# A change to a kernel

A Trainium2 kernel in Tile for eight cores. Each change is traced through the code before it is run; then its result is given, and at the end why.

## The inputs

From the reference program:

~~~python
kernel_name = 'mk_sandwich_d1_jaxref_r8_631e5f'
~~~

The reference program's inputs, by name, type and shape, before any split over the cores:

~~~text
L0_attn_x: bfloat16 [4, 512, 256]
L0_attn_Wq1: bfloat16 [256, 128]
L0_attn_Wq2: bfloat16 [128, 512]
L0_attn_Wk1: bfloat16 [256, 128]
L0_attn_Wk2: bfloat16 [128, 512]
L0_attn_Wv: bfloat16 [256, 512]
L0_attn_Wo: bfloat16 [512, 256]
L0_attn_norm_w: bfloat16 [512]
L0_ffn_W1: bfloat16 [6, 1024, 256]
L0_ffn_B1: bfloat16 [6, 1024]
L0_ffn_W2: bfloat16 [6, 256, 1024]
L0_ffn_B2: bfloat16 [6, 256]
L0_ffn_LN_G: bfloat16 [5, 256]
L0_ffn_LN_B: bfloat16 [5, 256]
~~~

## The kernel

This version passes the check below.

~~~python
import numpy as np
import concourse.bass as bass
from concourse import mybir
from concourse.masks import make_identity
AF = mybir.ActivationFunctionType
ALU = mybir.AluOpType
BF = mybir.dt.bfloat16
F32 = mybir.dt.float32
CORES = ("core_a", "core_b", "hbm")
HALO = 96
NT = HALO + 256
D = 256
NB = 6
def input_shard_spec():
    return {
        "L0_attn_x": (("core_a", "core_b"), None, None),
        "L0_ffn_W1": (None, CORES, None),
        "L0_ffn_W2": (None, None, CORES),
        "L0_ffn_B1": (None, CORES),
    }
PW = 514
def kernel(tc, ins, outs):
    nc = tc.nc
    groups = [list(range(8))]
    x = ins["L0_attn_x"]
    out = outs[0]
    mask_src = nc.inline_tensor(
        np.concatenate([np.zeros((128, 1)), np.ones((128, 1))]).astype(np.float32), name="halo_mask")
    with (
        tc.sbuf_pool(name="const", bufs=1) as cp,
        tc.sbuf_pool(name="work", bufs=2) as wp,
        tc.psum_pool(name="ps", bufs=2) as pp,
    ):
        def ph(name="h"):
            return pp.tile([128, 2, 512], F32, tag="h", name=name)
        def py(name="y"):
            return pp.tile([128, 512], F32, tag="y", name=name)
        def pt(dtype=F32, name="t"):
            return pp.tile([128, 512 if dtype == F32 else 1024], dtype, tag="t", name=name)
        half = nc.sync.partition_id() % 2
        x_sb = cp.tile([128, 2, D], BF, name="x_sb")
        x_h = cp.tile([128, D], BF, name="x_h")
        mask = cp.tile([128, 1], F32, name="mask")
        w1s = cp.tile([128, NB, D], BF, name="w1s")
        w2s = cp.tile([128, 2, NB, 128], BF, name="w2s")
        wk1 = cp.tile([128, 2, 128], BF, name="wk1")
        wq1 = cp.tile([128, 2, 128], BF, name="wq1")
        wk2 = cp.tile([128, 512], BF, name="wk2")
        wq2 = cp.tile([128, 512], BF, name="wq2")
        wv = cp.tile([128, 2, 512], BF, name="wv")
        wo = cp.tile([128, 4, D], BF, name="wo")
        prm = cp.tile([32, 128], BF, name="prm")
        bbc = cp.tile([128, 5 * D], BF, name="bbc")
        brow = cp.tile([128, NB * D], BF, name="brow")
        nc.vector.memset(prm[:], 0.0)
        nc.vector.memset(brow[:].bitcast(F32), 0.0)
        nc.sync.dma_start(out=x_sb[:], in_=x[0, bass.ds(half * 256, 256), :].rearrange("(t p) d -> p t d", p=128))
        nc.sync.dma_start(out=x_h[0:HALO, :], in_=x[0, bass.ds(half * (256 - HALO), HALO), :])
        nc.sync.dma_start(out=mask[:], in_=mask_src[bass.ds(half * 128, 128), :])
        nc.scalar.dma_start(out=wk1[:], in_=ins["L0_attn_Wk1"].rearrange("(c p) m -> p c m", p=128))
        nc.scalar.dma_start(out=wk2[:], in_=ins["L0_attn_Wk2"][:, :])
        nc.scalar.dma_start(out=prm[6:16, :], in_=ins["L0_ffn_LN_G"].rearrange("n (r p) -> (n r) p", p=128))
        nc.scalar.dma_start(out=prm[16:20, :], in_=ins["L0_attn_norm_w"].rearrange("(r p) -> r p", p=128))
        nc.scalar.dma_start(out=prm[0:6, :], in_=ins["L0_ffn_B1"][:, :])
        nc.sync.dma_start(out=wv[:], in_=ins["L0_attn_Wv"].rearrange("(c p) m -> p c m", p=128))
        nc.sync.dma_start(out=wq1[:], in_=ins["L0_attn_Wq1"].rearrange("(c p) m -> p c m", p=128))
        nc.sync.dma_start(out=wq2[:], in_=ins["L0_attn_Wq2"][:, :])
        nc.sync.dma_start(out=w1s[:], in_=ins["L0_ffn_W1"].rearrange("n h d -> h n d"))
        for c in range(2):
            nc.sync.dma_start(out=w2s[:, c], in_=ins["L0_ffn_W2"][:, c * 128:(c + 1) * 128, :].rearrange("n d h -> d n h"))
        nc.sync.dma_start(out=bbc[:], in_=ins["L0_ffn_LN_B"].rearrange("(o n) d -> o (n d)", o=1).partition_broadcast(128))
        nc.sync.dma_start(out=brow[0:1, :], in_=ins["L0_ffn_B2"].rearrange("(o n) d -> o (n d)", o=1))
        nc.sync.dma_start(out=brow[1:2, D:], in_=ins["L0_ffn_LN_B"].rearrange("(o n) d -> o (n d)", o=1))
        nc.sync.dma_start(out=wo[:], in_=ins["L0_attn_Wo"].rearrange("(c p) m -> p c m", p=128))
        ident = cp.tile([128, 128], BF, name="ident")
        make_identity(nc, ident[:])
        nhalf = cp.tile([128, 1], F32, name="nhalf")
        nc.gpsimd.memset(nhalf[:], -0.5)
        quarter = cp.tile([128, 1], F32, name="quarter")
        nc.gpsimd.memset(quarter[:], 0.25)
        hlf = cp.tile([128, 1], F32, name="hlf")
        nc.gpsimd.memset(hlf[:], 0.5)
        ones2 = cp.tile([128, 128], BF, name="ones2")
        nc.gpsimd.memset(ones2[:], 0.0)
        nc.gpsimd.memset(ones2[0:2, :], 1.0)
        warm = cp.tile([128, 1], F32, name="warm")
        nc.scalar.activation(warm[:], hlf[:], AF.Silu)
        stats = []
        for k in range(4):
            st = cp.tile([128, 9], F32, name=f"st{k}")
            nc.gpsimd.memset(st[:, 6:8], 0.0)
            nc.gpsimd.memset(st[:, 8:9], 256 * 1e-5)
            stats.append(st)
        scount = [0]
        def rpow(v, rows=128):
            r = wp.tile([128, 1], F32, name="rstd", bufs=4)
            nc.gpsimd.tensor_tensor(r[0:rows], v, nhalf[0:rows], op=ALU.pow)
            return r
        def stats_of(src, rows=128, eps=True):
            st = stats[scount[0] % 4]
            scount[0] += 1
            mv = wp.tile([128, 2], F32, name="mv", bufs=4)
            nc.vector.bn_stats(st[0:rows, 0:6], src)
            nc.vector.bn_aggr(mv[0:rows], st[0:rows, 0:9 if eps else 6])
            return mv
        def normed(src, rows=128, msk=None):
            mv = stats_of(src, rows)
            r = rpow(mv[0:rows, 1:2], rows)
            xc = wp.tile([128, D], BF, name="xc", bufs=3)
            nc.vector.tensor_scalar(xc[0:rows], src, mv[0:rows, 0:1], None, op0=ALU.subtract)
            xn = wp.tile([128, D], BF, name="xn", bufs=3)
            if msk is None:
                nc.vector.tensor_scalar(xn[0:rows], xc[0:rows], r[0:rows], None, op0=ALU.mult)
            else:
                nc.vector.tensor_scalar(xn[0:rows], xc[0:rows], r[0:rows], msk, op0=ALU.mult, op1=ALU.mult)
            return xn
        def transposed(xn, rows=128):
            p = pt(BF, name="xTp")
            for c in range(2):
                nc.tensor.transpose(p[:, c * 128:c * 128 + rows], xn[0:rows, c * 128:(c + 1) * 128], ident[0:rows, 0:rows])
            return p
        xnT = cp.tile([128, 2, NT], BF, name="xnT")
        tiles = [(x_sb[:, 0], 128, HALO, None), (x_sb[:, 1], 128, HALO + 128, None), (x_h, HALO, 0, mask)]
        for j, (src, rows, col, msk) in enumerate(tiles):
            xn = normed(src[0:rows, :], rows, None if msk is None else msk[0:rows])
            p = transposed(xn, rows)
            nc.scalar.copy(xnT[:, :, col:col + rows], p[:, 0:256].rearrange("p (c t) -> p c t", c=2)[:, :, 0:rows])
        k1T = cp.tile([128, NT], BF, name="k1T")
        q1T = cp.tile([128, 256], BF, name="q1T")
        p = py(name="k1p")
        for c in range(2):
            nc.tensor.matmul(p[:, 0:NT], wk1[:, c], xnT[:, c, :], start=c == 0, stop=c == 1)
        nc.vector.tensor_copy(k1T[:], p[:, 0:NT])
        p = py(name="q1p")
        for c in range(2):
            nc.tensor.matmul(p[:, 0:256], wq1[:, c], xnT[:, c, HALO:NT], start=c == 0, stop=c == 1)
        nc.vector.tensor_copy(q1T[:], p[:, 0:256])
        pc = cp.tile([128, 32], F32, name="pc")
        gd = cp.tile([128, 10, 128], BF, name="gd")
        negw = cp.tile([128, 4], F32, name="negw")
        wos = cp.tile([128, 4, D], BF, name="wos")
        def params():
            p = pt(BF, name="pT")
            nc.tensor.transpose(p[:, 0:32], prm[:], ident[0:32, 0:32])
            nc.vector.tensor_copy(pc[:], p[:, 0:32])
            nc.vector.tensor_scalar(negw[:], pc[:, 16:20], -0.5, None, op0=ALU.mult)
        mineT = cp.tile([128, NB, PW], BF, name="mineT")
        pieces = [(0, 1), (1, 1), (2, 2), (4, 2)]
        every = [cp.tile([128, 8, n * PW], BF, name=f"every{i}") for i, n in pieces]
        def w_of(i):
            for (s, n), e in zip(pieces, every):
                if s <= i < s + n:
                    return e[:, :, (i - s) * PW:(i - s + 1) * PW]
        def prep(i):
            p = pt(BF, name="wT")
            for c in range(2):
                nc.tensor.transpose(p[:, c * 128:(c + 1) * 128], w1s[:, i, c * 128:(c + 1) * 128], ident[:])
            for c in range(2):
                nc.tensor.transpose(p[:, 256 + c * 128:256 + (c + 1) * 128], w2s[:, c, i, :], ident[:])
            bias = mineT[:, i, 512:514].bitcast(F32)
            if i == 0:
                nc.scalar.copy(mineT[:, i, 0:512], p[:, 0:512])
                nc.vector.tensor_copy(bias, pc[:, 0:1])
            else:
                nc.scalar.copy(mineT[:, i, 256:512], p[:, 256:512])
                for c in range(2):
                    g = pc[:, 4 + i * 2 + c:5 + i * 2 + c]
                    nc.vector.tensor_scalar(mineT[:, i, c * 128:(c + 1) * 128], p[:, c * 128:(c + 1) * 128], g, None, op0=ALU.mult)
                junk = wp.tile([128, D], BF, name="junkb")
                nc.vector.tensor_tensor_reduce(junk[:], w1s[:, i, :], bbc[:, (i - 1) * D:i * D], op0=ALU.mult, op1=ALU.add,
                                               scale=1.0, scalar=pc[:, i:i + 1], accum_out=bias)
                for c in range(2):
                    g = pc[:, 4 + i * 2 + c:5 + i * 2 + c]
                    nc.vector.tensor_scalar(gd[:, (i - 1) * 2 + c], ident[:], g, None, op0=ALU.mult)
        def send(cc, k):
            s, n = pieces[k]
            cc.remote_dma_broadcast_einops(
                every[k][:].bitcast(F32), mineT[:, s:s + n, :].rearrange("p n f -> p (n f)").bitcast(F32), remote_sem=cc.sems[k],
                repeat="R p f -> S p R f")
        oT = cp.tile([128, 4, 256], BF, name="oT")
        def att_c(c):
            cs = slice(c * 128, (c + 1) * 128)
            kv_ps = ph(name="kvp")
            nc.tensor.matmul(kv_ps[:, 0, 0:NT], wk2[:, cs], k1T[:], start=True, stop=True)
            for e in range(2):
                nc.tensor.matmul(kv_ps[:, 1, 0:NT], wv[:, e, cs], xnT[:, e, :], start=e == 0, stop=e == 1)
            q_ps = py(name="qp")
            nc.tensor.matmul(q_ps[:, 0:256], wq2[:, cs], q1T[:], start=True, stop=True)
            f = wp.tile([128, NT], F32, name="f")
            f2 = wp.tile([128, NT], F32, name="f2")
            a = wp.tile([128, NT], F32, name="a")
            kv = wp.tile([128, NT], F32, name="kv")
            h = wp.tile([128, NT], BF, name="hscan")
            q = wp.tile([128, 256], BF, name="q")
            nc.scalar.activation(f[:], kv_ps[:, 0, 0:NT], AF.Tanh, scale=0.5)
            nc.scalar.activation(f2[:], f[:], AF.Tanh, scale=0.25, bias=quarter[:])
            if c % 2:
                nc.vector.tensor_scalar(a[:], f2[:], 0.5, 0.5, op0=ALU.mult, op1=ALU.add)
            else:
                nc.scalar.activation(a[:], f2[:], AF.Identity, scale=0.5, bias=hlf[:])
            nc.scalar.activation(q[:], q_ps[:, 0:256], AF.Silu)
            nc.vector.scalar_tensor_tensor(kv[:], f2[:], 1.0, kv_ps[:, 1, 0:NT], op0=ALU.subtract, op1=ALU.mult)
            nc.vector.tensor_tensor_scan(h[:], a[:], kv[:], 0.0, op0=ALU.mult, op1=ALU.add)
            eng = nc.vector if c == 3 else nc.gpsimd
            eng.tensor_tensor(oT[:, c, :], q[:], h[:, HALO:NT], op=ALU.mult)
        with tc.collective(replica_groups=groups, shared_outs=[e[:] for e in every], sems=4) as cc:
            params()
            prep(0)
            send(cc, 0)
            prep(1)
            send(cc, 1)
            for c in range(4):
                att_c(c)
            prep(2)
            prep(3)
            send(cc, 2)
            prep(4)
            prep(5)
            send(cc, 3)
            for k in range(4):
                cc.wait_inc(cc.sems[k], 16, acquire=[every[k][:]])
        for c in range(4):
            nc.vector.tensor_scalar(wos[:, c], wo[:, c], negw[:, c:c + 1], None, op0=ALU.mult)
        x1 = [None, None]
        xT = [None, None]
        def to_xT(j, xn):
            p = transposed(xn)
            t = wp.tile([128, 2, 128], BF, name="xT", bufs=4)
            nc.vector.tensor_copy(t[:].rearrange("p c t -> p (c t)"), p[:, 0:256])
            xT[j] = t
        def attn_out(j):
            js = slice(j * 128, (j + 1) * 128)
            p = py(name="att")
            for c in range(4):
                nc.tensor.matmul(p[:, 0:256], oT[:, c, js], wos[:, c], start=c == 0, stop=c == 3)
            g = pt(name="gram")
            for c in range(4):
                nc.tensor.matmul(g[:, 0:128], oT[:, c, js], oT[:, c, js], start=c == 0, stop=c == 3)
            mv = stats_of(p[:, 0:256], eps=False)
            junk = wp.tile([128, 128], F32, name="junk")
            ms = wp.tile([128, 1], F32, name="ms")
            nc.vector.tensor_tensor_reduce(junk[:], g[:, 0:128], ident[:], op0=ALU.mult, op1=ALU.add,
                                           scale=1.0, scalar=2048e-6, accum_out=ms[:])
            v2 = wp.tile([128, 1], F32, name="v2")
            nc.vector.scalar_tensor_tensor(v2[:], ms[:], 1e-5 / 2048, mv[:, 1:2], op0=ALU.mult, op1=ALU.add)
            r = rpow(v2[:])
            z = wp.tile([128, D], F32, name="z")
            nc.vector.tensor_scalar(z[:], p[:, 0:256], mv[:, 0:1], None, op0=ALU.subtract)
            xo = cp.tile([128, D], F32, name=f"x1_{j}")
            nc.vector.scalar_tensor_tensor(xo[:], z[:], r[:], x_sb[:, j], op0=ALU.mult, op1=ALU.add)
            x1[j] = xo
            return normed(xo[:])
        o_mine = cp.tile([128, 2, D], BF, name="o_mine")
        o_all = [cp.tile([128, 8, D], BF, name=f"o_all{j}") for j in range(2)]
        def final(j, y):
            mv = stats_of(y[:, 0:256])
            r = rpow(mv[:, 1:2])
            z = wp.tile([128, D], F32, name="z")
            nc.vector.tensor_scalar(z[:], y[:, 0:256], mv[:, 0:1], None, op0=ALU.subtract)
            nc.vector.scalar_tensor_tensor(o_mine[:, j], z[:], r[:], x1[j][:], op0=ALU.mult, op1=ALU.add)
        xn0 = attn_out(0)
        to_xT(0, xn0)
        pend = attn_out(1)
        E = mybir.EngineType
        with tc.manual_schedule(engines={E.PE, E.Activation, E.DVE}):
            for s in range(2 * NB):
                i, j = s // 2, s % 2
                w = w_of(i)
                hp = ph(name="hp")
                hv = hp[:].rearrange("p b (c t) -> p (b c) t", c=4)
                t = xT[j]
                hT = wp.tile([128, 8, 128], BF, name="hT")
                for r in range(8):
                    for c in range(2):
                        nc.tensor.matmul(hv[:, r], w[:, r, c * 128:(c + 1) * 128], t[:, c], start=c == 0, stop=c == 1)
                for r in range(8):
                    nc.scalar.activation(hT[:, r], hv[:, r], AF.Gelu, bias=w[:, r, 512:514].bitcast(F32))
                y = py(name="yf")
                nc.tensor.matmul(y[:, 0:256], ones2[:], brow[:, i * D:(i + 1) * D], start=True, stop=False)
                for c in range(2):
                    nc.tensor.matmul(y[:, c * 128:(c + 1) * 128], t[:, c], ident[:] if i == 0 else gd[:, (i - 1) * 2 + c],
                                     start=False, stop=False)
                for r in range(8):
                    nc.tensor.matmul(y[:, 0:256], hT[:, r], w[:, r, 256:512], start=False, stop=r == 7)
                    if r == 4 and pend is not None:
                        to_xT(1 - j, pend)
                        pend = None
                if i < NB - 1:
                    pend = normed(y[:, 0:256])
                else:
                    final(j, y)
        with tc.collective(replica_groups=groups, shared_outs=[o[:] for o in o_all], sems=2) as cc:
            for j in range(2):
                cc.remote_dma_broadcast_einops(o_all[j][:], o_mine[:, j], remote_sem=cc.sems[j], repeat="R p f -> S p R f")
            for j in range(2):
                cc.wait_inc(cc.sems[j], 16, acquire=[o_all[j][:]])
        ov = out.rearrange("b (h t p) d -> t p (b h) d", t=2, p=128)
        for j in range(2):
            nc.sync.dma_start(out=ov[j], in_=o_all[j][:])
~~~

## The check

Each version is built for the chip and then run in the instruction-level simulator with its race detector on. The run must end, and the outputs must be finite and agree with the reference within bounds. A version can fail by a data race, a semaphore race, a deadlock, NaN or inf, wrong values, a read of memory that it has not written, or a refusal by the build. The simulator fills memory that was never written with NaN and refuses most reads of bytes that still belong to an earlier tile. Tile gives a tile its slot at its first write; tiles of one tag take their slots in the order in which the code first writes them, while other ready work may be reordered; a deadlock over slots is found when the kernel is built. The race detector takes semaphore waits and drains, with what follows from them, as order. Queue order serves between TensorE's matmuls and transposes, except in the row-tile case below; on another engine it does not order a compute instruction's write after an earlier compute instruction's read, whatever the distance. It also counts as data races, when nothing orders them, two engines on one PSUM bank and 32-partition quadrant, reads included; two matmuls from different row tiles of one tiling mode into one bank and quadrant; and two Pool instructions in which different Q7 cores both read or both write the same 16 partitions, the cores being counted from each operand's start partition. A wait on an engine's compute instruction covers its earlier compute instructions. Most reads of SBUF or PSUM bytes last written under another tensor's name are refused, padding included.

## Change 1, to the kernel above

~~~diff
--- before.py
+++ after.py
@@ -18,7 +18,8 @@
         "L0_ffn_W2": (None, None, CORES),
         "L0_ffn_B1": (None, CORES),
     }
-PW = 514
+PW = 512
+SH = 0.5
 def kernel(tc, ins, outs):
     nc = tc.nc
     groups = [list(range(8))]
@@ -50,41 +51,50 @@
         wv = cp.tile([128, 2, 512], BF, name="wv")
         wo = cp.tile([128, 4, D], BF, name="wo")
         prm = cp.tile([32, 128], BF, name="prm")
+        gbc = cp.tile([128, 5 * D], BF, name="gbc")
         bbc = cp.tile([128, 5 * D], BF, name="bbc")
         brow = cp.tile([128, NB * D], BF, name="brow")
         nc.vector.memset(prm[:], 0.0)
-        nc.vector.memset(brow[:].bitcast(F32), 0.0)
+        nc.gpsimd.memset(brow[:].bitcast(F32), 0.0)
+        nc.gpsimd.memset(brow[64:65, 0:D], 1.0)
         nc.sync.dma_start(out=x_sb[:], in_=x[0, bass.ds(half * 256, 256), :].rearrange("(t p) d -> p t d", p=128))
         nc.sync.dma_start(out=x_h[0:HALO, :], in_=x[0, bass.ds(half * (256 - HALO), HALO), :])
         nc.sync.dma_start(out=mask[:], in_=mask_src[bass.ds(half * 128, 128), :])
         nc.scalar.dma_start(out=wk1[:], in_=ins["L0_attn_Wk1"].rearrange("(c p) m -> p c m", p=128))
         nc.scalar.dma_start(out=wk2[:], in_=ins["L0_attn_Wk2"][:, :])
+        nc.scalar.dma_start(out=wq1[:], in_=ins["L0_attn_Wq1"].rearrange("(c p) m -> p c m", p=128))
+        nc.scalar.dma_start(out=wq2[:], in_=ins["L0_attn_Wq2"][:, :])
+        nc.scalar.dma_start(out=prm[0:6, :], in_=ins["L0_ffn_B1"][:, :])
         nc.scalar.dma_start(out=prm[6:16, :], in_=ins["L0_ffn_LN_G"].rearrange("n (r p) -> (n r) p", p=128))
         nc.scalar.dma_start(out=prm[16:20, :], in_=ins["L0_attn_norm_w"].rearrange("(r p) -> r p", p=128))
-        nc.scalar.dma_start(out=prm[0:6, :], in_=ins["L0_ffn_B1"][:, :])
         nc.sync.dma_start(out=wv[:], in_=ins["L0_attn_Wv"].rearrange("(c p) m -> p c m", p=128))
-        nc.sync.dma_start(out=wq1[:], in_=ins["L0_attn_Wq1"].rearrange("(c p) m -> p c m", p=128))
-        nc.sync.dma_start(out=wq2[:], in_=ins["L0_attn_Wq2"][:, :])
         nc.sync.dma_start(out=w1s[:], in_=ins["L0_ffn_W1"].rearrange("n h d -> h n d"))
         for c in range(2):
             nc.sync.dma_start(out=w2s[:, c], in_=ins["L0_ffn_W2"][:, c * 128:(c + 1) * 128, :].rearrange("n d h -> d n h"))
-        nc.sync.dma_start(out=bbc[:], in_=ins["L0_ffn_LN_B"].rearrange("(o n) d -> o (n d)", o=1).partition_broadcast(128))
+        lnb, lng = ins["L0_ffn_LN_B"].rearrange("(o n) d -> o (n d)", o=1), ins["L0_ffn_LN_G"].rearrange("(o n) d -> o (n d)", o=1)
+        nc.sync.dma_start(out=gbc[:], in_=lng.partition_broadcast(128))
+        nc.sync.dma_start(out=bbc[:], in_=lnb.partition_broadcast(128))
+        nc.sync.dma_start(out=wo[:], in_=ins["L0_attn_Wo"].rearrange("(c p) m -> p c m", p=128))
         nc.sync.dma_start(out=brow[0:1, :], in_=ins["L0_ffn_B2"].rearrange("(o n) d -> o (n d)", o=1))
-        nc.sync.dma_start(out=brow[1:2, D:], in_=ins["L0_ffn_LN_B"].rearrange("(o n) d -> o (n d)", o=1))
-        nc.sync.dma_start(out=wo[:], in_=ins["L0_attn_Wo"].rearrange("(c p) m -> p c m", p=128))
+        nc.sync.dma_start(out=brow[32:33, D:], in_=lnb)
+        nc.sync.dma_start(out=brow[64:65, D:], in_=lng)
         ident = cp.tile([128, 128], BF, name="ident")
         make_identity(nc, ident[:])
-        nhalf = cp.tile([128, 1], F32, name="nhalf")
+        nhalf = cp.tile([128, 3], F32, name="nhalf")
         nc.gpsimd.memset(nhalf[:], -0.5)
         quarter = cp.tile([128, 1], F32, name="quarter")
         nc.gpsimd.memset(quarter[:], 0.25)
         hlf = cp.tile([128, 1], F32, name="hlf")
         nc.gpsimd.memset(hlf[:], 0.5)
+        mv3 = cp.tile([128, 3, 2], F32, name="mv3")
+        nc.gpsimd.memset(mv3[:], 1.0)
+        bmg = cp.tile([128, NB, D], BF, name="bmg")
+        nc.gpsimd.memset(bmg[:, 0, :], -1.0)
         ones2 = cp.tile([128, 128], BF, name="ones2")
         nc.gpsimd.memset(ones2[:], 0.0)
-        nc.gpsimd.memset(ones2[0:2, :], 1.0)
-        warm = cp.tile([128, 1], F32, name="warm")
-        nc.scalar.activation(warm[:], hlf[:], AF.Silu)
+        nc.gpsimd.memset(ones2[0:1, :], 1.0)
+        nc.gpsimd.memset(ones2[32:33, :], 1.0)
+        nc.gpsimd.memset(ones2[64:65, :], -SH)
         stats = []
         for k in range(4):
             st = cp.tile([128, 9], F32, name=f"st{k}")
@@ -92,50 +102,33 @@
             nc.gpsimd.memset(st[:, 8:9], 256 * 1e-5)
             stats.append(st)
         scount = [0]
-        def rpow(v, rows=128):
+        def rpow(v):
             r = wp.tile([128, 1], F32, name="rstd", bufs=4)
-            nc.gpsimd.tensor_tensor(r[0:rows], v, nhalf[0:rows], op=ALU.pow)
+            nc.gpsimd.tensor_tensor(r[:], v, nhalf[:, 0:1], op=ALU.pow)
             return r
-        def stats_of(src, rows=128, eps=True):
+        def stats_of(src, rows=128, eps=True, mv=None):
             st = stats[scount[0] % 4]
             scount[0] += 1
-            mv = wp.tile([128, 2], F32, name="mv", bufs=4)
+            if mv is None:
+                mv = wp.tile([128, 2], F32, name="mv", bufs=4)[:]
             nc.vector.bn_stats(st[0:rows, 0:6], src)
             nc.vector.bn_aggr(mv[0:rows], st[0:rows, 0:9 if eps else 6])
             return mv
-        def normed(src, rows=128, msk=None):
-            mv = stats_of(src, rows)
-            r = rpow(mv[0:rows, 1:2], rows)
+        def normed(src):
+            mv = stats_of(src)
+            r = rpow(mv[:, 1:2])
             xc = wp.tile([128, D], BF, name="xc", bufs=3)
-            nc.vector.tensor_scalar(xc[0:rows], src, mv[0:rows, 0:1], None, op0=ALU.subtract)
+            nc.vector.tensor_scalar(xc[:], src, mv[:, 0:1], None, op0=ALU.subtract)
             xn = wp.tile([128, D], BF, name="xn", bufs=3)
-            if msk is None:
-                nc.vector.tensor_scalar(xn[0:rows], xc[0:rows], r[0:rows], None, op0=ALU.mult)
-            else:
-                nc.vector.tensor_scalar(xn[0:rows], xc[0:rows], r[0:rows], msk, op0=ALU.mult, op1=ALU.mult)
+            nc.vector.tensor_scalar(xn[:], xc[:], r[:], SH, op0=ALU.mult, op1=ALU.add)
             return xn
         def transposed(xn, rows=128):
             p = pt(BF, name="xTp")
             for c in range(2):
                 nc.tensor.transpose(p[:, c * 128:c * 128 + rows], xn[0:rows, c * 128:(c + 1) * 128], ident[0:rows, 0:rows])
             return p
-        xnT = cp.tile([128, 2, NT], BF, name="xnT")
-        tiles = [(x_sb[:, 0], 128, HALO, None), (x_sb[:, 1], 128, HALO + 128, None), (x_h, HALO, 0, mask)]
-        for j, (src, rows, col, msk) in enumerate(tiles):
-            xn = normed(src[0:rows, :], rows, None if msk is None else msk[0:rows])
-            p = transposed(xn, rows)
-            nc.scalar.copy(xnT[:, :, col:col + rows], p[:, 0:256].rearrange("p (c t) -> p c t", c=2)[:, :, 0:rows])
-        k1T = cp.tile([128, NT], BF, name="k1T")
-        q1T = cp.tile([128, 256], BF, name="q1T")
-        p = py(name="k1p")
-        for c in range(2):
-            nc.tensor.matmul(p[:, 0:NT], wk1[:, c], xnT[:, c, :], start=c == 0, stop=c == 1)
-        nc.vector.tensor_copy(k1T[:], p[:, 0:NT])
-        p = py(name="q1p")
-        for c in range(2):
-            nc.tensor.matmul(p[:, 0:256], wq1[:, c], xnT[:, c, HALO:NT], start=c == 0, stop=c == 1)
-        nc.vector.tensor_copy(q1T[:], p[:, 0:256])
         pc = cp.tile([128, 32], F32, name="pc")
+        b1c = cp.tile([128, 6], F32, name="b1c")
         gd = cp.tile([128, 10, 128], BF, name="gd")
         negw = cp.tile([128, 4], F32, name="negw")
         wos = cp.tile([128, 4, D], BF, name="wos")
@@ -144,41 +137,73 @@
             nc.tensor.transpose(p[:, 0:32], prm[:], ident[0:32, 0:32])
             nc.vector.tensor_copy(pc[:], p[:, 0:32])
             nc.vector.tensor_scalar(negw[:], pc[:, 16:20], -0.5, None, op0=ALU.mult)
+            nc.vector.tensor_scalar(b1c[:], pc[:, 0:6], 1.0 / (SH * 256), None, op0=ALU.mult)
         mineT = cp.tile([128, NB, PW], BF, name="mineT")
         pieces = [(0, 1), (1, 1), (2, 2), (4, 2)]
         every = [cp.tile([128, 8, n * PW], BF, name=f"every{i}") for i, n in pieces]
+        wg = cp.tile([128, NB - 1, D], BF, name="wg")
+        wn = cp.tile([128, NB, D], BF, name="wn")
+        cadd = cp.tile([128, NB], F32, name="cadd")
         def w_of(i):
             for (s, n), e in zip(pieces, every):
                 if s <= i < s + n:
                     return e[:, :, (i - s) * PW:(i - s + 1) * PW]
-        def prep(i):
+        def gain_bias(lo, hi):
+            sl = slice((lo - 1) * D, (hi - 1) * D)
+            nc.vector.scalar_tensor_tensor(bmg[:, lo:hi, :].rearrange("p n d -> p (n d)"), bbc[:, sl], 1.0 / SH, gbc[:, sl],
+                                           op0=ALU.mult, op1=ALU.subtract)
+        def gain(i):
+            nc.gpsimd.tensor_tensor(wg[:, i - 1, :], w1s[:, i, :], gbc[:, (i - 1) * D:i * D], op=ALU.mult)
+        def fold(i):
+            junk = wp.tile([128, D], BF, name="junkb")
+            nc.vector.tensor_tensor_reduce(junk[:], w1s[:, i, :], bmg[:, i, :], op0=ALU.mult, op1=ALU.add,
+                                           scale=1.0 / 256, scalar=b1c[:, i:i + 1], accum_out=cadd[:, i:i + 1])
+            nc.vector.tensor_scalar(wn[:, i, :], w1s[:, 0, :] if i == 0 else wg[:, i - 1, :], cadd[:, i:i + 1], None, op0=ALU.add)
+        def turn(i, cp_eng=None):
             p = pt(BF, name="wT")
             for c in range(2):
-                nc.tensor.transpose(p[:, c * 128:(c + 1) * 128], w1s[:, i, c * 128:(c + 1) * 128], ident[:])
+                nc.tensor.transpose(p[:, c * 128:(c + 1) * 128], wn[:, i, c * 128:(c + 1) * 128], ident[:])
             for c in range(2):
                 nc.tensor.transpose(p[:, 256 + c * 128:256 + (c + 1) * 128], w2s[:, c, i, :], ident[:])
-            bias = mineT[:, i, 512:514].bitcast(F32)
-            if i == 0:
-                nc.scalar.copy(mineT[:, i, 0:512], p[:, 0:512])
-                nc.vector.tensor_copy(bias, pc[:, 0:1])
-            else:
-                nc.scalar.copy(mineT[:, i, 256:512], p[:, 256:512])
-                for c in range(2):
-                    g = pc[:, 4 + i * 2 + c:5 + i * 2 + c]
-                    nc.vector.tensor_scalar(mineT[:, i, c * 128:(c + 1) * 128], p[:, c * 128:(c + 1) * 128], g, None, op0=ALU.mult)
-                junk = wp.tile([128, D], BF, name="junkb")
-                nc.vector.tensor_tensor_reduce(junk[:], w1s[:, i, :], bbc[:, (i - 1) * D:i * D], op0=ALU.mult, op1=ALU.add,
-                                               scale=1.0, scalar=pc[:, i:i + 1], accum_out=bias)
-                for c in range(2):
-                    g = pc[:, 4 + i * 2 + c:5 + i * 2 + c]
-                    nc.vector.tensor_scalar(gd[:, (i - 1) * 2 + c], ident[:], g, None, op0=ALU.mult)
+            (cp_eng or nc.scalar.copy)(mineT[:, i, :], p[:, 0:512])
+        def gains(i):
+            for c in range(2):
+                g = pc[:, 4 + i * 2 + c:5 + i * 2 + c]
+                nc.scalar.mul(gd[:, (i - 1) * 2 + c], ident[:], g)
         def send(cc, k):
             s, n = pieces[k]
             cc.remote_dma_broadcast_einops(
-                every[k][:].bitcast(F32), mineT[:, s:s + n, :].rearrange("p n f -> p (n f)").bitcast(F32), remote_sem=cc.sems[k],
+                every[k][:], mineT[:, s:s + n, :].rearrange("p n f -> p (n f)"), remote_sem=cc.sems[k],
                 repeat="R p f -> S p R f")
+        xnT = cp.tile([128, 2, NT], BF, name="xnT")
+        k1T = cp.tile([128, NT], BF, name="k1T")
+        q1T = cp.tile([128, 256], BF, name="q1T")
+        def prelude():
+            warm = cp.tile([128, 1], F32, name="warm")
+            nc.scalar.activation(warm[:], hlf[:], AF.Silu)
+            tiles = [(x_sb[:, 0], 128, HALO), (x_sb[:, 1], 128, HALO + 128), (x_h, HALO, 0)]
+            for j, (src, rows, col) in enumerate(tiles):
+                stats_of(src[0:rows, :], rows, mv=mv3[:, j])
+            r3 = cp.tile([128, 3], F32, name="r3")
+            nc.gpsimd.tensor_tensor(r3[:], mv3[:, :, 1], nhalf[:], op=ALU.pow)
+            nc.vector.tensor_tensor(r3[0:HALO, 2:3], r3[0:HALO, 2:3], mask[0:HALO], op=ALU.mult)
+            for j, (src, rows, col) in enumerate(tiles):
+                xn = wp.tile([128, D], BF, name="xn0", bufs=3)
+                nc.vector.tensor_scalar(xn[0:rows], src[0:rows, :], mv3[0:rows, j, 0:1], r3[0:rows, j:j + 1],
+                                        op0=ALU.subtract, op1=ALU.mult)
+                p = transposed(xn, rows)
+                (nc.vector.tensor_copy if j == 1 else nc.scalar.copy)(
+                    xnT[:, :, col:col + rows], p[:, 0:256].rearrange("p (c t) -> p c t", c=2)[:, :, 0:rows])
+            p = py(name="k1p")
+            for c in range(2):
+                nc.tensor.matmul(p[:, 0:NT], wk1[:, c], xnT[:, c, :], start=c == 0, stop=c == 1)
+            nc.scalar.copy(k1T[:], p[:, 0:NT])
+            p = py(name="q1p")
+            for c in range(2):
+                nc.tensor.matmul(p[:, 0:256], wq1[:, c], xnT[:, c, HALO:NT], start=c == 0, stop=c == 1)
+            nc.vector.tensor_copy(q1T[:], p[:, 0:256])
         oT = cp.tile([128, 4, 256], BF, name="oT")
-        def att_c(c):
+        def att_mm(c):
             cs = slice(c * 128, (c + 1) * 128)
             kv_ps = ph(name="kvp")
             nc.tensor.matmul(kv_ps[:, 0, 0:NT], wk2[:, cs], k1T[:], start=True, stop=True)
@@ -186,6 +211,8 @@
                 nc.tensor.matmul(kv_ps[:, 1, 0:NT], wv[:, e, cs], xnT[:, e, :], start=e == 0, stop=e == 1)
             q_ps = py(name="qp")
             nc.tensor.matmul(q_ps[:, 0:256], wq2[:, cs], q1T[:], start=True, stop=True)
+            return kv_ps, q_ps
+        def att_c(c, kv_ps, q_ps):
             f = wp.tile([128, NT], F32, name="f")
             f2 = wp.tile([128, NT], F32, name="f2")
             a = wp.tile([128, NT], F32, name="a")
@@ -201,26 +228,8 @@
             nc.scalar.activation(q[:], q_ps[:, 0:256], AF.Silu)
             nc.vector.scalar_tensor_tensor(kv[:], f2[:], 1.0, kv_ps[:, 1, 0:NT], op0=ALU.subtract, op1=ALU.mult)
             nc.vector.tensor_tensor_scan(h[:], a[:], kv[:], 0.0, op0=ALU.mult, op1=ALU.add)
-            eng = nc.vector if c == 3 else nc.gpsimd
+            eng = nc.vector if c % 2 else nc.gpsimd
             eng.tensor_tensor(oT[:, c, :], q[:], h[:, HALO:NT], op=ALU.mult)
-        with tc.collective(replica_groups=groups, shared_outs=[e[:] for e in every], sems=4) as cc:
-            params()
-            prep(0)
-            send(cc, 0)
-            prep(1)
-            send(cc, 1)
-            for c in range(4):
-                att_c(c)
-            prep(2)
-            prep(3)
-            send(cc, 2)
-            prep(4)
-            prep(5)
-            send(cc, 3)
-            for k in range(4):
-                cc.wait_inc(cc.sems[k], 16, acquire=[every[k][:]])
-        for c in range(4):
-            nc.vector.tensor_scalar(wos[:, c], wo[:, c], negw[:, c:c + 1], None, op0=ALU.mult)
         x1 = [None, None]
         xT = [None, None]
         def to_xT(j, xn):
@@ -228,28 +237,37 @@
             t = wp.tile([128, 2, 128], BF, name="xT", bufs=4)
             nc.vector.tensor_copy(t[:].rearrange("p c t -> p (c t)"), p[:, 0:256])
             xT[j] = t
-        def attn_out(j):
+        def attn_mm(j):
             js = slice(j * 128, (j + 1) * 128)
+            g = pt(name="gram")
+            for c in range(4):
+                nc.tensor.matmul(g[:, 0:128], oT[:, c, js], oT[:, c, js], start=c == 0, stop=c == 3)
             p = py(name="att")
             for c in range(4):
                 nc.tensor.matmul(p[:, 0:256], oT[:, c, js], wos[:, c], start=c == 0, stop=c == 3)
-            g = pt(name="gram")
-            for c in range(4):
-                nc.tensor.matmul(g[:, 0:128], oT[:, c, js], oT[:, c, js], start=c == 0, stop=c == 3)
-            mv = stats_of(p[:, 0:256], eps=False)
-            junk = wp.tile([128, 128], F32, name="junk")
-            ms = wp.tile([128, 1], F32, name="ms")
-            nc.vector.tensor_tensor_reduce(junk[:], g[:, 0:128], ident[:], op0=ALU.mult, op1=ALU.add,
-                                           scale=1.0, scalar=2048e-6, accum_out=ms[:])
-            v2 = wp.tile([128, 1], F32, name="v2")
-            nc.vector.scalar_tensor_tensor(v2[:], ms[:], 1e-5 / 2048, mv[:, 1:2], op0=ALU.mult, op1=ALU.add)
-            r = rpow(v2[:])
-            z = wp.tile([128, D], F32, name="z")
-            nc.vector.tensor_scalar(z[:], p[:, 0:256], mv[:, 0:1], None, op0=ALU.subtract)
-            xo = cp.tile([128, D], F32, name=f"x1_{j}")
-            nc.vector.scalar_tensor_tensor(xo[:], z[:], r[:], x_sb[:, j], op0=ALU.mult, op1=ALU.add)
-            x1[j] = xo
-            return normed(xo[:])
+            return g, p
+        def attn_out(gps):
+            z, mvs, rs, xns = [], [], [], []
+            for g, p in gps:
+                junk = wp.tile([128, 128], F32, name="junk")
+                ms = wp.tile([128, 1], F32, name="ms")
+                nc.vector.tensor_tensor_reduce(junk[:], g[:, 0:128], ident[:], op0=ALU.mult, op1=ALU.add,
+                                               scale=1.0, scalar=2048e-6, accum_out=ms[:])
+                mv = stats_of(p[:, 0:256], eps=False)
+                v2 = wp.tile([128, 1], F32, name="v2")
+                nc.vector.scalar_tensor_tensor(v2[:], ms[:], 1e-5 / 2048, mv[:, 1:2], op0=ALU.mult, op1=ALU.add)
+                rs.append(rpow(v2[:]))
+                mvs.append(mv)
+            for j, (g, p) in enumerate(gps):
+                zt = wp.tile([128, D], F32, name="z")
+                nc.vector.tensor_scalar(zt[:], p[:, 0:256], mvs[j][:, 0:1], None, op0=ALU.subtract)
+                xo = cp.tile([128, D], F32, name=f"x1_{j}")
+                nc.vector.scalar_tensor_tensor(xo[:], zt[:], rs[j][:], x_sb[:, j], op0=ALU.mult, op1=ALU.add)
+                x1[j] = xo
+                xns.append(normed(xo[:]))
+                if j == 0:
+                    to_xT(0, xns[0])
+            return xns[1]
         o_mine = cp.tile([128, 2, D], BF, name="o_mine")
         o_all = [cp.tile([128, 8, D], BF, name=f"o_all{j}") for j in range(2)]
         def final(j, y):
@@ -258,11 +276,59 @@
             z = wp.tile([128, D], F32, name="z")
             nc.vector.tensor_scalar(z[:], y[:, 0:256], mv[:, 0:1], None, op0=ALU.subtract)
             nc.vector.scalar_tensor_tensor(o_mine[:, j], z[:], r[:], x1[j][:], op0=ALU.mult, op1=ALU.add)
-        xn0 = attn_out(0)
-        to_xT(0, xn0)
-        pend = attn_out(1)
+        warm2 = cp.tile([128, 1], F32, name="warm2")
         E = mybir.EngineType
-        with tc.manual_schedule(engines={E.PE, E.Activation, E.DVE}):
+        ENG = {E.PE, E.Activation, E.DVE}
+        with tc.collective(replica_groups=groups, shared_outs=[e[:] for e in every], sems=4) as cc:
+            with tc.manual_schedule(engines=ENG):
+                prelude()
+                m0 = att_mm(0)
+                params()
+                m1 = att_mm(1)
+                fold(0)
+                turn(0)
+                send(cc, 0)
+                att_c(0, *m0)
+                m2 = att_mm(2)
+                gain(1)
+                att_c(1, *m1)
+                m3 = att_mm(3)
+                gain_bias(1, 2)
+                fold(1)
+                turn(1)
+                gain(2)
+                gain(3)
+                send(cc, 1)
+                att_c(2, *m2)
+                gain_bias(2, 4)
+                for c in range(2):
+                    nc.vector.tensor_scalar(wos[:, c], wo[:, c], negw[:, c:c + 1], None, op0=ALU.mult)
+                att_c(3, *m3)
+                for c in range(2, 4):
+                    nc.vector.tensor_scalar(wos[:, c], wo[:, c], negw[:, c:c + 1], None, op0=ALU.mult)
+                nc.scalar.activation(warm2[:], hlf[:], AF.Gelu)
+                gps = [attn_mm(0), attn_mm(1)]
+                pend = attn_out(gps)
+                fold(2)
+                fold(3)
+                turn(2)
+                turn(3)
+                send(cc, 2)
+                gains(1)
+                gains(2)
+                gain(4)
+                gain(5)
+                gain_bias(4, 6)
+                fold(4)
+                fold(5)
+                turn(4)
+                turn(5)
+                send(cc, 3)
+                for i in range(3, 6):
+                    gains(i)
+            for k in range(4):
+                cc.wait_inc(cc.sems[k], 16, acquire=[every[k][:]])
+        with tc.manual_schedule(engines=ENG):
             for s in range(2 * NB):
                 i, j = s // 2, s % 2
                 w = w_of(i)
@@ -273,8 +339,8 @@
                 for r in range(8):
                     for c in range(2):
                         nc.tensor.matmul(hv[:, r], w[:, r, c * 128:(c + 1) * 128], t[:, c], start=c == 0, stop=c == 1)
-                for r in range(8):
-                    nc.scalar.activation(hT[:, r], hv[:, r], AF.Gelu, bias=w[:, r, 512:514].bitcast(F32))
+                for r in range(0, 8, 2):
+                    nc.scalar.activation(hT[:, r:r + 2], hv[:, r:r + 2], AF.Gelu)
                 y = py(name="yf")
                 nc.tensor.matmul(y[:, 0:256], ones2[:], brow[:, i * D:(i + 1) * D], start=True, stop=False)
                 for c in range(2):
~~~

### Trace

1. Hunks in order.
 - `PW` 514→512, new `SH = 0.5`: strides of `mineT`, `every`, `w_of`.
 - Loads: new `gbc`; `brow` memset moves to Pool with ones at `brow[64:65, 0:D]`; LN_B goes to row 32, LN_G to row 64; wq1/wq2 change queue.
 - Constants: `nhalf` [128,3], `mv3`, `bmg`, rows 0/32/64 of `ones2`.
 - `stats_of` takes `mv`; `normed` adds SH.
 - `prep` splits into `gain_bias`, `gain`, `fold`, `turn`, `gains`; new `wg`, `wn`, `cadd`, `b1c`.
 - `send` drops its bitcasts.
 - `prelude`, `att_mm`/`att_c`, `attn_mm`/`attn_out`; all placed in `manual_schedule` inside the first collective.
 - Gelu in pairs, without bias.

2. Layout of the sent weights. `turn` writes `mineT[:, i, :]` (512 columns) from `p[:, 0:512]`: 0:256 is W1 transposed, 256:512 is W2. For i=0, `w_of` gives columns 0:512 of every0; for i=3, s=2, columns 512:1024 of every2; for i=5, s=4, 512:1024 of every4. The FFN reads `w[:, r, c*128:(c+1)*128]` and `w[:, r, 256:512]`, and no reader of 512:514 remains. Both sides of `send` are bf16, n*512 per peer, as `o_mine`/`o_all` already are. The shapes match.

3. Is the first-layer bias lost with `bias=` gone? The input is now x' = xn + 0.5, by `r[:], SH, op0=mult, op1=add`. The weights are g·w + c with c = sum(w·bmg)/256 + B1/128, `b1c` being scaled by 1/(0.5*256) and bmg = b/0.5 − g. Since xn sums to zero over 256 columns, the product is sum(g·w·xn) + 0.5·sum(g·w) + 128c, which equals sum(g·w·xn) + sum(w·b) + B1. For i=0, bmg = −1 stands for g=1, b=0. This takes `scale` to act on the product and `scalar` to be the reduction's start; the old calls had scale 1.0, so they do not show it, and the builder's definition is not printed. The ordinary reading gives the right sum.

4. Does the shift leak into the residual? `t` against `gd` (or ident) gives g·xn + 0.5g. The `ones2`/`brow` matmul adds B2 (row 0 × 1), LN_B (row 32 × 1) and −0.5·g (row 64 × −SH). For i=0, row 32 columns 0:D stay zero and row 64 has 1.0, so −0.5 is added. All other rows are zero. The shift cancels exactly in intent; −0.5 is exact in bf16. Rounding of xn+0.5 is somewhat coarser than that of xn near zero, and w+c is rounded once more. These are bf16-sized errors; the margin of the bounds is not printed.

5. Pool memsets at other start partitions. `brow[:]` memset: partition 64 belongs to core 4. `brow[64:65, 0:D]`, counted from its start, is served by core 0. Likewise `ones2[32:33, :]` and `ones2[64:65, :]` after `ones2[:]`. Could the zero land last? The Trainium skill's GPSIMD engine reference says consecutive Pool instructions are not a barrier between cores, so a semaphore wait is needed. These writes overlap under one tile name, so they are write-after-write dependencies that Tile records, and Tile is responsible for their semaphores. Whether it emits a wait within Pool's own queue is not visible in the printed lines; this remains the most exposed new access. The DMA rows 0, 32 and 64 of `brow` are ordered after the memsets the same way. Start partitions 32 and 64 are quadrant starts.

6. `prelude`. `mv3` is filled with 1.0 first, then `bn_aggr` writes `mv[0:rows]` on `mv3[:, j]`: 128, 128 and 96 rows. The pow reads all [128,3] at stride 2; rows 96..127 of column 2 hold 1.0, so nothing unwritten is read. `r3[0:HALO, 2:3]` is multiplied by the mask, and (x−mean)·r·mask equals the old value. Both pointer scalars are fp32, as the Trainium skill's VectorE page requires. For j=2, transpose writes p columns 0:96 and 128:224, and the copy reads just those through `[:, :, 0:rows]`. Nothing unwritten is reached here.

7. PSUM slots under fixed order. Tag h has 2 slots of 2 banks, y 2, t 2: 8 banks. h: m0 and m1 fill both; m2 comes after `att_c(0)`, m3 after `att_c(1)`. y: k1p, q1p are copied out, then qp0, qp1; qp2 follows qp0's Silu, qp3 follows qp1's. `att` 0 and 1 follow `att_c(2)` and `att_c(3)`. t: params and turn(0), turn(1) are drained by copies; two grams fill both slots, and `to_xT(0)` comes after both grams' `tensor_tensor_reduce`. In the FFN loop hp and yf rotate as before. A cycle would need an instruction waiting on a later one in code order; none was found.

8. SBUF slots. rstd (4): rs0, rs1, then the two of `normed`; mv (4) the same. xn (3): xns[0], xns[1], then the loop's first, while `pend` is consumed at r == 4 of s=0. v2, ms, junk and z have 2 each, used twice. `stats` rotates st3, st0, st1, st2 after the prelude's three. There is no holder beyond its slot count.

9. Sources before reads. `fold(0)` reads w1s, bmg row 0 (Pool memset) and b1c from `params`, which precedes it. `fold(1)` follows `gain(1)` and `gain_bias(1, 2)`; folds 2, 3 follow `gain(2)`, `gain(3)`, `gain_bias(2, 4)`; folds 4, 5 follow their own. `gain_bias(4, 6)` uses sl 768:1280, the end of gbc and bbc. `wos` is written in two halves before `attn_mm`; `gd` for 1..5 before the FFN loop. `gain` on Pool touches SBUF only.

10. Gelu pairs. `hv[:, r:r + 2]` for r = 0, 2, 4, 6 gives pairs (0,1), (2,3) in bank 0 and (4,5), (6,7) in bank 1, so no pair straddles a bank. PE writes and ACT reads of the tile stay tracked by bank, so each pair waits for the writes to its bank.

11. Builder legality. `nc.scalar.mul` with a [128,1] fp32 `g`: ScalarE's scale may be a per-partition operand. Accumulation goes to fp32 `cadd`. Added space is mainly gbc 2560, bmg 3072, wg 2560, wn 3072 bytes, little beside the limit. `manual_schedule` inside a collective is not shown by the passing code; the printed lines give no reason for a refusal.

12. Weighing. The algebra closes in steps 3 and 4 and slots in steps 7 and 8. The riskiest access is `nc.gpsimd.memset(brow[64:65, 0:D], 1.0)` after the whole-tile memset; it rests on Tile's write-after-write edge for `brow`. Next is precision from the shift. The forecast is a pass, with a Pool data race as the chief alternative.

Verdict before the run: it passes the check (chance of passing: 70 in 100).

### Result

The version passed the check.

## Why change 1 passed

A near version read memory that it had not written, or went out of bounds:

~~~text
concourse.bass_interp.WorkerFailure: Worker process crashed during simulation: 1 (exit code 1), 2 (exit code 1), 4 (exit code 1), 6 (exit code 1), 8 (exit code 1)
Worker 1 raised RuntimeError: Attempt to read data for sbuf tensor wg_185 (id: 42) accessed memory that's uninitialized
(The other workers' errors are in this exception's `raised`, and on stderr.)
~~~

From that version to this one:

~~~diff
--- before.py
+++ after.py
@@ -288,4 +288,5 @@
                 fold(0)
                 turn(0)
+                send(cc, 0)
                 att_c(0, *m0)
                 m2 = att_mm(2)
@@ -298,4 +299,5 @@
                 gain(2)
                 gain(3)
+                send(cc, 1)
                 att_c(2, *m2)
                 gain_bias(2, 4)
@@ -312,6 +314,9 @@
                 turn(2)
                 turn(3)
+                send(cc, 2)
                 gains(1)
                 gains(2)
+                gain(4)
+                gain(5)
                 gain_bias(4, 6)
                 fold(4)
@@ -319,8 +324,7 @@
                 turn(4)
                 turn(5)
+                send(cc, 3)
                 for i in range(3, 6):
                     gains(i)
-            for k in range(4):
-                send(cc, k)
             for k in range(4):
                 cc.wait_inc(cc.sems[k], 16, acquire=[every[k][:]])
~~~

The folded weights could most easily have been read before they were made. `fold(i)` for i of 1 or more reads `wg[:, i - 1, :]`, and the only writer of that slice is `gain(i)`, a Pool product. Here all five are issued before their fold: `gain(1)`, then `gain(2)` and `gain(3)`, then `gain(4)` and `gain(5)` ahead of `fold(4)` and `fold(5)`. Tile sees Pool write `wg` and VectorE read it, so it makes the wait.

The near version has no `gain(4)` or `gain(5)`, so `wg[:, 3, :]` and `wg[:, 4, :]` have no writer. Its message, a read of uninitialized `wg_185`, fits. The reader is likely `fold(4)`, since the message names the tensor but not the instruction. The rule comes from the message and the check: memory never written may as a rule not be read by a VectorE instruction such as `fold(4)`. A call left out gives Tile no write to order, so no semaphore can help.

The sends also sit elsewhere in the near version, but they read `mineT`, not `wg`, and do not explain that message. The 0.5 shift carries the bias into the first product through `bmg` and `b1c`, and the -SH row of `ones2` takes the shift out of the residual; the pass agrees with that algebra.

On a chip. No chip run of this version is shown, and a pass in the simulator leaves that open.

The trace in hindsight. The forecast was right. Step 9 decided it: folds 4 and 5 "follow their own" gains, though it did not quote `gain(4)` and `gain(5)`. Step 8 is false in one place: "v2, ms, junk and z have 2 each, used twice". The tag z is written four times, twice in `attn_out` and twice in `final`; its two slots still suffice. Step 6 overstates a rule: the VectorE page requires two pointer scalars to share a dtype, not to be fp32, and two fp32 scalars meet that. The result settles, for this check, the doubts left open in step 3 on `scale` and `scalar`, step 4 on the bounds, step 5 on the Pool memsets of `brow` and `ones2`, and step 11 on `manual_schedule` inside the collective. Steps 3, 5 and 11 leaned on builder behaviour that is not printed.

To carry over. When one preparation routine is split into several calls placed by hand, list for each slice of the intermediate tile the call that writes it, and check that this call exists before the first read, for every index.
